# Completion signals for the two-part load of the transposed node features in the edge-list stage

A Trainium2 kernel in raw Bass, reviewed for correctness before it was run.

## The reference

~~~python
import numpy as np
import jax
import jax.numpy as jnp
def _softmax(x, axis=-1):
    return jax.nn.softmax(x, axis=axis)
def _gelu(x):
    return jax.nn.gelu(x, approximate=True)
def _silu(x):
    return jax.nn.silu(x)
def _sigmoid(x):
    return jax.nn.sigmoid(x)
def _layernorm(x, axis=-1, eps=1e-05):
    m = jnp.mean(x, axis=axis, keepdims=True)
    v = jnp.var(x, axis=axis, keepdims=True)
    return (x - m) / jnp.sqrt(v + eps)
def _scatter_add(tgt, idx, src, axis=0):
    return tgt.at[idx].add(src)
def _segment_sum(src, seg, n):
    return jax.ops.segment_sum(src, seg, n)
kernel_name = 'mk_gnn_resnorm_d4_gnn_r32_29bca6'
def setup_inputs(seed: int=0):
    np.random.seed(seed)
    _w = jnp.asarray
    def _rec_inputs():
        import jax
        import jax.numpy as jnp
        _gk = jax.random.key(seed)
        x = -0.0003713 + 1 * jax.random.normal(jax.random.fold_in(_gk, 1), (3125, 128), jnp.float32)
        src = jax.random.randint(jax.random.fold_in(_gk, 2), (100000,), 0, 3125, jnp.int32)
        dst = jnp.minimum((3125 * jax.random.uniform(jax.random.fold_in(_gk, 3), (100000,)) ** 2.0).astype(jnp.int32), 99999)
        _o = jnp.argsort(dst, stable=True)
        src = src[_o]
        dst = dst[_o]
        edge_attr_32 = 0.000189758 + 1.00013 * jax.random.normal(jax.random.fold_in(_gk, 12), (100000, 32), jnp.float32)
        edge_attr_64 = -5.3897e-05 + 0.999841 * jax.random.normal(jax.random.fold_in(_gk, 13), (100000, 64), jnp.float32)
        edge_weight = -0.000414295 + 0.999828 * jax.random.normal(jax.random.fold_in(_gk, 15), (100000,), jnp.float32)
        return (x, src, dst, edge_attr_32, edge_attr_64, edge_weight)
    x, src, dst, edge_attr_32, edge_attr_64, edge_weight = _rec_inputs()
    def _L0_gnn_setup():
        import jax, jax.numpy as jnp
        import numpy as np
        N = 3125
        E = 12500
        ND = 128
        ED = 64
        HD = 128
        EPS = 1e-05
        def _layernorm(x, g, b):
            m = x.mean(-1, keepdims=True)
            v = ((x - m) ** 2).mean(-1, keepdims=True)
            return (x - m) / jnp.sqrt(v + EPS) * g + b
        key = jax.random.key(seed)
        ks = jax.random.split(key, 16)
        def lin(k, fi, fo):
            s = 1.0 / np.sqrt(fi)
            kw, kb = jax.random.split(k)
            return (jax.random.uniform(kw, (fi, fo), jnp.float32, -s, s), jax.random.uniform(kb, (fo,), jnp.float32, -s, s))
        msg_w1, msg_b1 = lin(ks[3], 2 * ND + ED, HD)
        msg_w2, msg_b2 = lin(ks[4], HD, HD)
        upd_w1, upd_b1 = lin(ks[5], ND + HD, HD)
        upd_w2, upd_b2 = lin(ks[6], HD, ND)
        return {'node_feats': jax.random.normal(ks[0], (N, ND), jnp.float32), 'edge_feats': jax.random.normal(ks[1], (E, ED), jnp.float32), 'edge_index': jax.random.randint(ks[2], (2, E), 0, N, dtype=jnp.int32), 'msg_w1': msg_w1, 'msg_b1': msg_b1, 'ln1_g': jnp.ones((HD,), jnp.float32), 'ln1_b': jnp.zeros((HD,), jnp.float32), 'msg_w2': msg_w2, 'msg_b2': msg_b2, 'upd_w1': upd_w1, 'upd_b1': upd_b1, 'ln2_g': jnp.ones((HD,), jnp.float32), 'ln2_b': jnp.zeros((HD,), jnp.float32), 'upd_w2': upd_w2, 'upd_b2': upd_b2}
    _L0_gnn_all = _L0_gnn_setup()
    _L0_gnn_in = {k: v for k, v in _L0_gnn_all.items() if k in ('msg_w1', 'msg_b1', 'ln1_g', 'ln1_b', 'msg_w2', 'msg_b2', 'upd_w1', 'upd_b1', 'ln2_g', 'ln2_b', 'upd_w2', 'upd_b2')}
    del _L0_gnn_all
    def _L1_gnn_setup():
        import jax, jax.numpy as jnp
        import numpy as np
        N_NODES = 3125
        N_EDGES = 50000
        D_FEAT = 128
        key = jax.random.key(seed)
        k1, k2, k3, k4 = jax.random.split(key, 4)
        feat = jax.random.normal(k1, (N_NODES, D_FEAT), dtype=jnp.float32)
        edge_weight = jax.random.normal(k2, (N_EDGES,), dtype=jnp.float32)
        beta = jnp.ones((1,), dtype=jnp.float32)
        eps = jnp.zeros((1,), dtype=jnp.float32)
        src = jax.random.randint(k3, (N_EDGES,), 0, N_NODES, dtype=jnp.int64)
        dst = jax.random.randint(k4, (N_EDGES,), 0, N_NODES, dtype=jnp.int64)
        return {'feat': feat, 'edge_weight': edge_weight, 'beta': beta, 'eps': eps, 'src': src, 'dst': dst}
    _L1_gnn_all = _L1_gnn_setup()
    _L1_gnn_in = {k: v for k, v in _L1_gnn_all.items() if k in ('beta', 'eps')}
    del _L1_gnn_all
    def _L2_gnn_setup():
        import jax, jax.numpy as jnp
        import numpy as np
        N_NODES = 3125
        N_EDGES = 50000
        IN_DIM = 128
        OUT_DIM = 128
        EDGE_DIM = 32
        EPS = 1e-05
        def _layernorm(h, gamma, beta):
            mu = jnp.mean(h, axis=-1, keepdims=True)
            var = jnp.var(h, axis=-1, keepdims=True)
            return (h - mu) * jax.lax.rsqrt(var + EPS) * gamma + beta
        key = jax.random.key(seed)
        ks = jax.random.split(key, 10)
        hid = OUT_DIM * 2
        x = jax.random.normal(ks[0], (N_NODES, IN_DIM), dtype=jnp.float32)
        edge_index = jax.random.randint(ks[1], (2, N_EDGES), 0, N_NODES, dtype=jnp.int64)
        edge_attr = jax.random.normal(ks[2], (N_EDGES, EDGE_DIM), dtype=jnp.float32)
        W1 = jax.random.normal(ks[3], (IN_DIM + EDGE_DIM, hid), dtype=jnp.float32) / np.sqrt(IN_DIM + EDGE_DIM)
        b1 = jnp.zeros((hid,), jnp.float32)
        g1 = jnp.ones((hid,), jnp.float32)
        be1 = jnp.zeros((hid,), jnp.float32)
        W2 = jax.random.normal(ks[4], (hid, OUT_DIM), dtype=jnp.float32) / np.sqrt(hid)
        b2 = jnp.zeros((OUT_DIM,), jnp.float32)
        Wu = jax.random.normal(ks[5], (IN_DIM + OUT_DIM, OUT_DIM), dtype=jnp.float32) / np.sqrt(IN_DIM + OUT_DIM)
        bu = jnp.zeros((OUT_DIM,), jnp.float32)
        gu = jnp.ones((OUT_DIM,), jnp.float32)
        beu = jnp.zeros((OUT_DIM,), jnp.float32)
        return {'x': x, 'edge_index': edge_index, 'edge_attr': edge_attr, 'W1': W1, 'b1': b1, 'g1': g1, 'be1': be1, 'W2': W2, 'b2': b2, 'Wu': Wu, 'bu': bu, 'gu': gu, 'beu': beu}
    _L2_gnn_all = _L2_gnn_setup()
    _L2_gnn_in = {k: v for k, v in _L2_gnn_all.items() if k in ('W1', 'b1', 'g1', 'be1', 'W2', 'b2', 'Wu', 'bu', 'gu', 'beu')}
    del _L2_gnn_all
    def _L3_gnn_setup():
        import jax, jax.numpy as jnp
        import numpy as np
        N_NODES = 10000
        N_EDGES = 20000
        IN_CH = 128
        OUT_CH = 128
        key = jax.random.key(seed)
        k1, k2, k3, k4 = jax.random.split(key, 4)
        x = jax.random.normal(k1, (N_NODES, IN_CH), dtype=jnp.float32)
        edge_index = jax.random.randint(k2, (2, N_EDGES), 0, N_NODES, dtype=jnp.int64)
        bound = 1.0 / np.sqrt(2 * IN_CH)
        W = jax.random.uniform(k3, (OUT_CH, 2 * IN_CH), dtype=jnp.float32, minval=-bound, maxval=bound)
        b = jax.random.uniform(k4, (OUT_CH,), dtype=jnp.float32, minval=-bound, maxval=bound)
        return {'x': x, 'W': W, 'b': b, 'edge_index': edge_index}
    _L3_gnn_all = _L3_gnn_setup()
    _L3_gnn_in = {k: v for k, v in _L3_gnn_all.items() if k in ('W', 'b')}
    del _L3_gnn_all
    return {'x': x, 'src': src, 'dst': dst, 'edge_attr_32': edge_attr_32, 'edge_attr_64': edge_attr_64, 'edge_weight': edge_weight, 'L0_gnn_msg_w1': _L0_gnn_in['msg_w1'], 'L0_gnn_msg_b1': _L0_gnn_in['msg_b1'], 'L0_gnn_ln1_g': _L0_gnn_in['ln1_g'], 'L0_gnn_ln1_b': _L0_gnn_in['ln1_b'], 'L0_gnn_msg_w2': _L0_gnn_in['msg_w2'], 'L0_gnn_msg_b2': _L0_gnn_in['msg_b2'], 'L0_gnn_upd_w1': _L0_gnn_in['upd_w1'], 'L0_gnn_upd_b1': _L0_gnn_in['upd_b1'], 'L0_gnn_ln2_g': _L0_gnn_in['ln2_g'], 'L0_gnn_ln2_b': _L0_gnn_in['ln2_b'], 'L0_gnn_upd_w2': _L0_gnn_in['upd_w2'], 'L0_gnn_upd_b2': _L0_gnn_in['upd_b2'], 'L1_gnn_beta': _L1_gnn_in['beta'], 'L1_gnn_eps': _L1_gnn_in['eps'], 'L2_gnn_W1': _L2_gnn_in['W1'], 'L2_gnn_b1': _L2_gnn_in['b1'], 'L2_gnn_g1': _L2_gnn_in['g1'], 'L2_gnn_be1': _L2_gnn_in['be1'], 'L2_gnn_W2': _L2_gnn_in['W2'], 'L2_gnn_b2': _L2_gnn_in['b2'], 'L2_gnn_Wu': _L2_gnn_in['Wu'], 'L2_gnn_bu': _L2_gnn_in['bu'], 'L2_gnn_gu': _L2_gnn_in['gu'], 'L2_gnn_beu': _L2_gnn_in['beu'], 'L3_gnn_W': _L3_gnn_in['W'], 'L3_gnn_b': _L3_gnn_in['b']}
def reference(x, src, dst, edge_attr_32, edge_attr_64, edge_weight, L0_gnn_msg_w1, L0_gnn_msg_b1, L0_gnn_ln1_g, L0_gnn_ln1_b, L0_gnn_msg_w2, L0_gnn_msg_b2, L0_gnn_upd_w1, L0_gnn_upd_b1, L0_gnn_ln2_g, L0_gnn_ln2_b, L0_gnn_upd_w2, L0_gnn_upd_b2, L1_gnn_beta, L1_gnn_eps, L2_gnn_W1, L2_gnn_b1, L2_gnn_g1, L2_gnn_be1, L2_gnn_W2, L2_gnn_b2, L2_gnn_Wu, L2_gnn_bu, L2_gnn_gu, L2_gnn_beu, L3_gnn_W, L3_gnn_b):
    import jax
    import jax.numpy as jnp
    def _L0_gnn_ref(node_feats, edge_feats, edge_index, msg_w1, msg_b1, ln1_g, ln1_b, msg_w2, msg_b2, upd_w1, upd_b1, ln2_g, ln2_b, upd_w2, upd_b2):
        import jax, jax.numpy as jnp
        import numpy as np
        N = 3125
        E = 12500
        ND = 128
        ED = 64
        HD = 128
        EPS = 1e-05
        def _layernorm(x, g, b):
            m = x.mean(-1, keepdims=True)
            v = ((x - m) ** 2).mean(-1, keepdims=True)
            return (x - m) / jnp.sqrt(v + EPS) * g + b
        src, tgt = (edge_index[0], edge_index[1])
        src_bi = jnp.concatenate([src, tgt], 0)
        tgt_bi = jnp.concatenate([tgt, src], 0)
        ef_bi = jnp.concatenate([edge_feats, edge_feats], 0)
        mi = jnp.concatenate([node_feats[src_bi], node_feats[tgt_bi], ef_bi], 1)
        h = jax.nn.relu(_layernorm(mi @ msg_w1 + msg_b1, ln1_g, ln1_b)) @ msg_w2 + msg_b2
        agg = jax.ops.segment_sum(h, tgt_bi, num_segments=node_feats.shape[0])
        ui = jnp.concatenate([node_feats, agg], 1)
        upd = jax.nn.relu(_layernorm(ui @ upd_w1 + upd_b1, ln2_g, ln2_b)) @ upd_w2 + upd_b2
        return node_feats + upd
    def _L1_gnn_ref(feat, edge_weight, beta, eps, src, dst):
        import jax, jax.numpy as jnp
        import numpy as np
        N_NODES = 3125
        N_EDGES = 50000
        D_FEAT = 128
        n = feat.shape[0]
        norm = jnp.sqrt(jnp.sum(feat * feat, axis=-1, keepdims=True))
        norm_h = feat / jnp.maximum(norm, 1e-12)
        e = beta[0] * edge_weight
        seg_max = jax.ops.segment_max(e, src, num_segments=n)
        p = jnp.exp(e - seg_max[src])
        seg_sum = jax.ops.segment_sum(p, src, num_segments=n)
        p = p / seg_sum[src]
        msg = norm_h[src] * p[:, None]
        agg = jax.ops.segment_sum(msg, dst, num_segments=n)
        return (1.0 + eps[0]) * feat + agg
    def _L2_gnn_ref(x, edge_index, edge_attr, W1, b1, g1, be1, W2, b2, Wu, bu, gu, beu):
        import jax, jax.numpy as jnp
        import numpy as np
        N_NODES = 3125
        N_EDGES = 50000
        IN_DIM = 128
        OUT_DIM = 128
        EDGE_DIM = 32
        EPS = 1e-05
        def _layernorm(h, gamma, beta):
            mu = jnp.mean(h, axis=-1, keepdims=True)
            var = jnp.var(h, axis=-1, keepdims=True)
            return (h - mu) * jax.lax.rsqrt(var + EPS) * gamma + beta
        row, col = (edge_index[0], edge_index[1])
        msg_in = jnp.concatenate([x[row], edge_attr], axis=-1)
        h = msg_in @ W1 + b1
        h = jax.nn.gelu(_layernorm(h, g1, be1), approximate=False)
        msg = h @ W2 + b2
        agg = jax.ops.segment_sum(msg, col, num_segments=x.shape[0])
        u = jnp.concatenate([x, agg], axis=-1) @ Wu + bu
        u = jax.nn.gelu(_layernorm(u, gu, beu), approximate=False)
        return u + x
    def _L3_gnn_ref(x, W, b, edge_index):
        import jax, jax.numpy as jnp
        import numpy as np
        N_NODES = 10000
        N_EDGES = 20000
        IN_CH = 128
        OUT_CH = 128
        src, dst = (edge_index[0], edge_index[1])
        x_i = x[dst]
        x_j = x[src]
        feat = jnp.concatenate([x_i, x_j - x_i], axis=-1)
        msg = feat @ W.T + b
        out = jax.ops.segment_max(msg, dst, num_segments=x.shape[0])
        return jnp.where(jnp.isfinite(out), out, 0.0)
    edge_index = jnp.stack([src, dst])
    x = _layernorm(x + _L0_gnn_ref(x, edge_attr_64, edge_index, L0_gnn_msg_w1, L0_gnn_msg_b1, L0_gnn_ln1_g, L0_gnn_ln1_b, L0_gnn_msg_w2, L0_gnn_msg_b2, L0_gnn_upd_w1, L0_gnn_upd_b1, L0_gnn_ln2_g, L0_gnn_ln2_b, L0_gnn_upd_w2, L0_gnn_upd_b2), axis=-1)
    x = _layernorm(x + _L1_gnn_ref(x, edge_weight, L1_gnn_beta, L1_gnn_eps, src, dst), axis=-1)
    x = _layernorm(x + _L2_gnn_ref(x, edge_index, edge_attr_32, L2_gnn_W1, L2_gnn_b1, L2_gnn_g1, L2_gnn_be1, L2_gnn_W2, L2_gnn_b2, L2_gnn_Wu, L2_gnn_bu, L2_gnn_gu, L2_gnn_beu), axis=-1)
    x = _layernorm(x + _L3_gnn_ref(x, L3_gnn_W, L3_gnn_b, edge_index), axis=-1)
    return x
_drawn_inputs = setup_inputs
def setup_inputs(seed=0):
    import zlib
    import numpy as np
    out = dict(_drawn_inputs(seed))
    spreads = {'L0_gnn_ln1_g': (1.0, 0.2),
     'L0_gnn_ln1_b': (0.0, 0.411),
     'L0_gnn_ln2_g': (1.0, 0.2),
     'L0_gnn_ln2_b': (0.0, 0.363),
     'L2_gnn_b1': (0.0, 0.1),
     'L2_gnn_g1': (1.0, 0.2),
     'L2_gnn_be1': (0.0, 0.1),
     'L2_gnn_b2': (0.0, 0.1),
     'L2_gnn_bu': (0.0, 0.8),
     'L2_gnn_gu': (1.0, 0.2),
     'L2_gnn_beu': (0.0, 0.1)}
    factors = {'edge_attr_64': 3.768,
     'edge_weight': 6.197,
     'L0_gnn_msg_b1': 4.205,
     'L0_gnn_upd_b1': 55.77}
    for name, (base, spread) in spreads.items():
        noise = np.random.default_rng([zlib.crc32(name.encode()), seed]).standard_normal(out[name].shape)
        drawn = base * np.exp(spread * noise) if base else spread * noise
        out[name] = jnp.asarray(drawn.astype(out[name].dtype))
    for name, factor in factors.items():
        out[name] = (out[name] * factor).astype(out[name].dtype)
    return out
~~~

## The kernel before

This version failed with a semaphore race:

~~~text
SemaphoreRace: PE (I-7500) waits for semaphore $107 lw0 >= 16, which can be met by SP (I-55) (incremented it to 16) and also by SP (I-56) (incremented it to 32): on hardware the wait may pass after either.
~~~

Parts that the change does not touch are left out, as marked.

~~~python
import concourse.bass as bass
from concourse import mybir
from contextlib import ExitStack
from dataclasses import dataclass
from typing import Callable
P = 128
N = 3125
NBLK = 25
NPAD = NBLK * P
DUMMY = NPAD - 1
E = 100000
NCH = 784
EP = NCH * P
CB = 4
C2 = 2 * CB
C4 = 4 * CB
NBAT = NCH // CB
NG = NBAT // 2
GE = 2 * CB * P
TR = NPAD + P
KT = 4
XW = 132
KD = 8
BIG = 3.0e38
MASK = 2.0 ** 120
MAGIC = float(0x5f3759df)
EPS = 1e-5
RS = 11
NOB = 8
HALF = ((0, 12), (12, NBLK))
# ... lines 31 to 33 left out
ALU = mybir.AluOpType
ACT = mybir.ActivationFunctionType
AX = mybir.AxisListType.X
# ... lines 37 to 44 left out
class Signals:
    def __init__(self, nc, ctx):
        self.nc, self.ctx, self.sems, self.count = nc, ctx, {}, {}
    def one(self, name):
        return self.ctx.enter_context(self.nc.semaphore(name))
# ... lines 50 to 65 left out
class Halves:
# ... lines 67 to 70 left out
    def one(self, h, fn, says=None):
# ... lines 72 to 74 left out
        if says is None:
            ins.then_inc(self.own.sem, self.own.up())
            self.done[h] = (self.own.sem, self.own.n)
        else:
            ins.then_inc(says.of(h), 1)
            self.done[h] = (says.of(h), says.at(h))
# ... lines 81 to 90 left out
class Arena:
# ... lines 92 to 95 left out
    def get(self, *shape, dt=F32):
        n = 1
        for s in shape:
            n *= s
        w = n if dt != BF16 else (n + 1) // 2
        w = (w + 7) // 8 * 8
        assert self.at + w <= self.words, (self.at, w)
# ... lines 103 to 124 left out
def rsqrt_op(e, j, v, rs, h, a, last=None):
# ... lines 126 to 132 left out
    if j % 3 == 0:
        return e.tensor_tensor(a, a, h, ALU.mult)
    out = rs if last is None or j < RS - 1 else last
    return e.scalar_tensor_tensor(out=out, in0=a, scalar=1.5, in1=rs, op0=ALU.add, op1=ALU.mult)
def build(nc, A, out):
    with ExitStack() as ctx:
        S = Signals(nc, ctx)
        one, take = S.one, S.take
        def sb(name, shape, dt=F32):
            return ctx.enter_context(nc.sbuf_tensor(name, [P] + shape, dt))
        def dram(name, shape, dt=F32):
            return nc.dram_tensor(name, shape, dt).ap()
        AW = 40400
        arena = Arena(sb("arena", [AW]), AW)
        PS = ctx.enter_context(nc.psum_tensor("PS", [P, 4096], F32))
# ... lines 148 to 209 left out
        PN = PS[:, 0:NPAD].rearrange("p (b f) -> p b f", f=P)
# ... lines 211 to 222 left out
        def center(e, w, n, parts, c, says=None):
# ... lines 224 to 229 left out
            if says is None:
                ins.then_inc(own.sem, own.up())
                e.wait_ge(own.sem, own.n)
            else:
                ins.then_inc(says, 1)
        def turn(e, src, a, b):
# ... lines 236 to 243 left out
        def per_edge(t):
            return t.rearrange("(p j) -> p j", j=NCH)
        v_ = vec[:, :, :]
        unsorted = {}
        def edge_lists():
            w1 = A["L0_gnn_msg_w1"]
            dI = arena.get(NCH, dt=I32)
            dP = arena.get(NCH, dt=I32)
            dPf = arena.get(NCH)
            sI = arena.get(NCH, dt=I32)
            wI = arena.get(NCH)
            dFt = arena.get(NCH)
            sFt = arena.get(NCH)
            kt = arena.get(NCH)
            kb = arena.get(NCH, dt=BF16)
            nb = arena.get(NCH, dt=BF16)
            dC = arena.get(NCH, dt=I32)
            sampI = arena.get(NCH, dt=I32)
            sampB = arena.get(NCH)
            xT = arena.get(NBLK, P)
            big = arena.get(NBLK, 2 * P)
            mark = arena.at
            junk = [arena.get(NCH) for _ in range(2)]
            loI, hiI = arena.get(NCH, dt=I32), arena.get(NCH, dt=I32)
            d0B, rel, out_w = arena.get(NG), arena.get(NG, 8), arena.get(NG, 8)
            arena.at = mark
            NW = 16
            KW = EP // NW
            keyI = arena.get(NCH, dt=I32)
            eI = arena.get(NCH, dt=I32)
            rk = arena.get(NCH)
            rank = arena.get(NCH)
            rankI = arena.get(NCH, dt=I32)
            neg1 = arena.get(1)
            mark = arena.at
            keys = arena.get(KW)
            jk = arena.get(KW, dt=BF16)
            arena.at = mark
            J = 14
            NQ = NCH // J
            FW = 99
            R = [arena.get(J, FW) for _ in range(2)]
            O = [arena.get(J * P) for _ in range(2)]
            rows = arena.get(3, 7, P)
            s_const, s_dve, s_pe = [one(n) for n in ("s_const", "s_dve", "s_pe")]
            ld_w, ld_first, ld_x, ld_d, ld_m, st = [take(n, t, 1, 16) for n, t in (
                ("le", 2), ("ls", 1), ("lw", 2), ("ld", 2), ("lt", 11), ("so", 8))]
            by_dve = {n: k + 1 for k, n in enumerate(("w1", "first", "part", "sorted", "conv", "masks", "ow"))}
            by_pe = {n: k + 1 for k, n in enumerate(("total", "owp"))}
            GT = [(b, min(2, NBLK - b)) for b in range(0, NBLK, 2)]
            tb, te, counted = take("C", len(GT)), take("t", len(GT)), take("V", NBLK - KD)
            f_iota, f_key, f_l, f_k, f_cnt, f_loop, f_rank, f_end = [
                one(n) for n in ("f_iota", "f_key", "f_l", "f_k", "f_cnt", "f_loop", "f_rank", "f_end")]
            f_a, f_b, f_s = [take(n, NQ, 2, c) for n, c in (("f_a", 16), ("f_b", 16), ("f_s", 16 * J))]
            f_c, f_ls, f_t, f_o, f_w = [take(n, NQ, m, c) for n, m, c in (
                ("f_a", 2, 16), ("f_ls", 1, 1), ("f_t", 1, 1), ("f_o", 1, 1), ("f_w", 2, 32))]
            f_own = Count(one("f_own"))
            f_rows, f_col, f_first = take("lk", 3, 1, 16), take("T", 2), take("r", 1)
            def is_unsorted(e, name):
                e.wait_ge(s_dve, by_dve["sorted"])
                unsorted[name] = e.value_load(flag[0:1, 1:2], min_val=0, max_val=EP)
                return e.If(unsorted[name] > 0)
            def sort_sp(e):
                e.wait_ge(f_key, 1)
                e.dma_start(keyR.rearrange("(p j) -> p j", j=NCH), keyI).then_inc(f_l, 16)
                e.wait_ge(f_l, 16)
                for w in range(NW):
                    e.wait_ge(f_cnt, w + 1)
                    e.dma_start(keys.bitcast(I32), row(keyR[w * KW:(w + 1) * KW], KW)).then_inc(f_k, 16)
                e.wait_ge(f_rank, 1)
                with nc.allow_non_contiguous_dma(reason="edge features beside each other"):
                    for q in range(NQ):
                        j0, r = q * J, R[q % 2]
                        if q >= 2:
                            e.wait_ge(f_s.of(q - 2), f_s.at(q - 2))
                        e.dma_start(r[:, :, 0:64], A["ea64"].rearrange("(p j) f -> p j f", j=NCH)[:, j0:j0 + J, :]
                                    ).then_inc(f_a.of(q), 16)
                        e.dma_start(r[:, :, 64:96], A["ea32"].rearrange("(p j) f -> p j f", j=NCH)[:, j0:j0 + J, :]
                                    ).then_inc(f_b.of(q), 16)
                for q in (NQ - 2, NQ - 1):
                    e.wait_ge(f_s.of(q), f_s.at(q))
                e.dma_start(srt[0:1, 0:1], neg1[0:1, :]).then_inc(f_l, 16)
                for q in range(NQ):
                    if q >= 2:
                        e.wait_ge(f_t.of(0), f_t.at(q - 2))
                    e.dma_start(R[q % 2], Rs[q * J * P:(q + 1) * J * P, :].rearrange("(j p) f -> p j f", p=P)
                                ).then_inc(f_c.of(q), 16)
                    if q >= 1:
                        o, c0 = O[(q - 1) % 2], (q - 1) * J * P
                        e.wait_ge(f_o.of(0), f_o.at(q - 1))
                        e.dma_start(eTs[:, c0:c0 + J * P], o[0:96, :]).then_inc(f_w.of(q - 1), 16)
                        e.dma_start(srt[:, 1 + c0:1 + c0 + J * P], o[96:99, :]).then_inc(f_w.of(q - 1), 16)
# ... lines 336 to 392 left out
                e.wait_ge(f_own.sem, f_own.n)
                for b in range(KD, NBLK):
                    e.tensor_scalar(junk[0], sampB, nodeid[:, b:b + 1], 0.0, ALU.is_le, ALU.add,
                                    accum_out=small[:, 0, b:b + 1]).then_inc(f_own.sem, f_own.up())
                    e.wait_ge(f_own.sem, f_own.n)
                e.tensor_scalar(small[:, 0, KD:NBLK], small[:, 0, KD:NBLK], 2.0, -float(NCH), ALU.mult, ALU.add
                                ).then_inc(f_own.sem, f_own.up())
                e.wait_ge(f_own.sem, f_own.n)
            def sort_pe(e):
                e.wait_ge(te.of(0), te.at(len(GT) - 1))
                for q in range(NQ):
                    e.wait_ge(f_c.of(q), f_c.at(q))
                    if q >= 1:
                        e.wait_ge(f_o.of(0), f_o.at(q - 1))
                    for j in range(J):
                        ins = e.transpose(PS[0:FW, j * P:(j + 1) * P], R[q % 2][:, j, :], ident[:, :])
                    ins.then_inc(f_t.of(0), 1)
                e.wait_ge(f_rows.of(0), f_rows.at(2))
                e.wait_ge(f_o.of(0), f_o.at(NQ - 1))
                for i in range(3):
                    for t in range(7):
                        o = 1024 * i + 112 * t + (64 if t >= 4 else 0)
                        ins = e.transpose(PS[:, o:o + 112], rows[0:112, i, t, :], ident[0:112, 0:112])
                ins.then_inc(f_col.of(0), 1)
                e.wait_ge(f_first.of(0), f_first.at(0))
                e.matmul(PS[:, 3072:3584], onesF[0:1, :], dstF[0:1, 0:512], start=True, stop=True)
                e.matmul(PS[:, 3584:3856], onesF[0:1, :], dstF[0:1, 512:784], start=True, stop=True).then_inc(f_col.of(0), 1)
            def sort_pool(e):
                e.iota(eI, [[1, NCH]], base=0, channel_multiplier=NCH).then_inc(f_iota, 1)
                e.wait_ge(f_rank, 1)
                for q in range(NQ):
                    j0, r = q * J, R[q % 2]
                    e.wait_ge(f_a.of(q), f_a.at(q))
                    e.wait_ge(f_b.of(q), f_b.at(q))
                    e.wait_ge(f_ls.of(0), f_ls.at(q))
                    for j in range(J):
                        e.indirect_dma_start(out=Rs, out_offset=at_rows(rankI[:, j0 + j:j0 + j + 1]),
                                             in_=r[:, j, :], in_offset=None).then_inc(f_s.of(q), 16)
                e.wait_ge(f_end, 64)
            def sp(e):
                for h in range(2):
                    e.dma_start(W1ab[:, h * P:(h + 1) * P], w1[h * P:(h + 1) * P, :]).then_inc(ld_w.of(0), 16)
                e.dma_start(sampI, row(A["dstC"][0, :], NCH)).then_inc(ld_first.of(0), 16)
                for h, (a, b) in enumerate(HALF):
                    e.dma_start(xT[:, a:b, :], A["xT"][:, a * P:b * P].rearrange("p (b n) -> p b n", n=P)
                                ).then_inc(ld_x.of(0), 16)
                e.dma_start(dI, per_edge(A["dst"][1:EP + 1])).then_inc(ld_d.of(0), 16)
                e.dma_start(dP, per_edge(A["dst"][0:EP])).then_inc(ld_d.of(0), 16)
                e.dma_start(sI, per_edge(A["src"])).then_inc(ld_m.of(0), 16)
                e.dma_start(wI, per_edge(A["edge_weight"])).then_inc(ld_m.of(0), 16)
                e.dma_start(beta[:, :], row(A["L1_gnn_beta"], 1)).then_inc(ld_m.of(0), 16)
                e.dma_start(We[0:64, 0:P], w1[2 * P:2 * P + 64, :]).then_inc(ld_m.of(0), 16)
                e.dma_start(We[64:65, 0:P], A["L0_gnn_msg_b1"].rearrange("(a n) -> a n", a=1)).then_inc(ld_m.of(0), 16)
                e.dma_start(srcI[:, :], A["srcC"][:, :]).then_inc(ld_m.of(0), 16)
                e.dma_start(dC, A["dstC"][:, :]).then_inc(ld_m.of(0), 16)
                e.dma_start(eF[:, :], A["ewC"][:, :]).then_inc(ld_m.of(0), 16)
                e.dma_start(cols[:, 0:1], A["L0_gnn_ln1_g"].rearrange("(n a) -> n a", a=1)).then_inc(ld_m.of(0), 16)
                e.dma_start(cols[:, 1:2], A["L0_gnn_ln1_b"].rearrange("(n a) -> n a", a=1)).then_inc(ld_m.of(0), 16)
                e.dma_start(epsc[:, :], row(A["L1_gnn_eps"], 1)).then_inc(ld_m.of(0), 16)
                stored = T0[0:NPAD, :].rearrange("(b p) d -> p b d", p=P)
                a, b = HALF[0]
                e.wait_ge(te.of(0), te.at(b // 2 - 1))
                e.dma_start(stored[:, a:b, :], big[:, a:b, :]).then_inc(st.of(0), 16)
                with is_unsorted(e, "sp"):
                    sort_sp(e)
                a, b = HALF[1]
                e.wait_ge(te.of(0), te.at(len(GT) - 1))
                e.dma_start(stored[:, a:b, :], big[:, a:b, :]).then_inc(st.of(0), 16)
                e.wait_ge(s_dve, by_dve["conv"])
                e.dma_start(per_edge(dF), dFt).then_inc(st.of(0), 16)
                e.dma_start(per_edge(sF), sFt).then_inc(st.of(0), 16)
                e.dma_start(per_edge(wF), wI).then_inc(st.of(0), 16)
                e.wait_ge(s_dve, by_dve["masks"])
                e.dma_start(per_edge(keepR), kb).then_inc(st.of(0), 16)
                e.dma_start(per_edge(negR), nb).then_inc(st.of(0), 16)
                e.wait_ge(s_const, 10)
                e.dma_start(T0[NPAD:TR, :].rearrange("p (a n) -> p a n", n=P), bc(zrow[:, 0:P], 2)).then_inc(st.of(0), 16)
                e.wait_ge(st.of(0), st.at(7))
            def pe(e):
                e.wait_ge(s_const, 8)
                e.wait_ge(s_dve, by_dve["w1"])
                for g, (b, n) in enumerate(GT):
                    e.wait_ge(ld_x.of(0), ld_x.at(0 if b < HALF[0][1] else 1))
                    if g >= 7:
                        e.wait_ge(te.of(0), te.at(g - 7))
                    for k in range(n):
                        ins = e.matmul(bank(g % 7)[:, k * 2 * P:(k + 1) * 2 * P], xT[:, b + k, :], W1ab[:, :],
                                       start=True, stop=True)
                    ins.then_inc(tb.of(0), 1)
                    if g == 7:
                        e.wait_ge(s_dve, by_dve["part"])
                        e.matmul(PS[:, 3584:3585], onesF[:, :], kt[:, 0:1], start=True, stop=True).then_inc(s_pe, 1)
                with is_unsorted(e, "pe"):
                    sort_pe(e)
                e.wait_ge(s_dve, by_dve["ow"])
                e.matmul(PS[:, 4000:4001], onesF[:, :], small[:, 13, 0:1], start=True, stop=True).then_inc(s_pe, 1)
            def dve(e):
                e.wait_ge(ld_w.of(0), ld_w.at(1))
                center(e, W1ab[:, 0:P], P, P, 0)
                center(e, W1ab[:, P:2 * P], P, P, 1, s_dve)
                e.wait_ge(s_const, 8)
                e.tensor_scalar(minus[:, :], nodeid[:, :], -1.0, None, ALU.mult)
                e.tensor_scalar(half[:, :], nodeid[:, :], 0.5, None, ALU.add)
                e.wait_ge(ld_first.of(0), ld_first.at(0))
                e.tensor_copy(sampB, sampI).then_inc(s_dve, 1)
                e.wait_ge(ld_d.of(0), ld_d.at(1))
                e.tensor_copy(dFt, dI)
                e.tensor_copy(dPf, dP).then_inc(own.sem, own.up())
                e.wait_ge(own.sem, own.n)
                e.tensor_tensor(kb, dPf, dFt, ALU.is_gt).then_inc(own.sem, own.up())
                e.wait_ge(own.sem, own.n)
                e.tensor_reduce(kt[:, 0:1], kb, AX, ALU.add).then_inc(s_dve, 1)
                e.wait_ge(ld_m.of(0), ld_m.at(10))
                e.tensor_copy(sFt, sI)
                e.wait_ge(s_pe, by_pe["total"])
                e.tensor_copy(flag[:, 1:2], PS[:, 3584:3585]).then_inc(s_dve, 1)
                center(e, We[0:65, 0:P], P, 65, 2)
                e.tensor_copy(We[0:65, P:2 * P], We[0:65, 0:P])
                with is_unsorted(e, "dve"):
                    sort_dve(e)
                e.tensor_scalar(wI, wI, beta[:, 0:1], None, ALU.mult).then_inc(s_dve, 1)
                e.tensor_tensor(kt, dFt, dPf, ALU.is_equal).then_inc(own.sem, own.up())
                e.wait_ge(own.sem, own.n)
                e.tensor_copy(kb, kt)
                e.tensor_scalar(nb, kt, -1.0, BIG, ALU.add, ALU.mult).then_inc(s_dve, 1)
                e.tensor_copy(dstF[:, :], dC)
                e.tensor_copy(d0B, sampB.rearrange("p (g c) -> p g c", c=8)[:, :, 0]).then_inc(own.sem, own.up())
                e.wait_ge(own.sem, own.n)
# ... lines 521 to 593 left out
        def edge_rows(e, n0, n, t, c0, sem):
            src = A["ea64T"] if n == 64 else A["ea32T"]
            with e.If(unsorted["sp"] > 0):
                e.dma_start(t, eTs[n0:n0 + n, c0:c0 + GE]).then_inc(sem, 16)
            with e.Else():
                e.dma_start(t, src[:, c0:c0 + GE]).then_inc(sem, 16)
        def L0_edges():
            meet = new_stage()
            NR = 8
            ND = 3
# ... lines 604 to 610 left out
            OT = [arena.get(CB * P) for _ in range(2)]
            r1, r2 = bank(2), [arena.get(CB, P) for _ in range(2)]
            s1 = [arena.get(CB * P) for _ in range(2)]
            OR = [arena.get(C2, P) for _ in range(2)]
# ... lines 615 to 630 left out
            OL = arena.get(C2, P)
            OH = arena.get(C2, NBLK)
            fst = arena.get(C2)
            RH = arena.get(C2, 2, NBLK)
            DM = [arena.get(C2 + 1, NBLK) for _ in range(2)]
            DS = [arena.get(C2 + 1, NBLK) for _ in range(2)]
            DX = arena.get(C2 + 1, NBLK)
# ... lines 638 to 640 left out
            gx = take("gx", NBAT, 1, 16 * CB)
            ld_e, ld_s, ld_w, ld_d = [take(n, NG, 3, 16) for n in ("le", "ls", "lw", "ld")]
            ld_k, ld_t = take("lk", NG, 4, 16), take("lt", NG, 4, 32)
            so = take("so", NBAT, 2, 16)
            tab = take("tb", NCH, KT, 16)
            ok, C, t_, S1, V, S2, S3, S4, sq, ex, OTd, D, Da = [take(n, NBAT) for n in (
# ... lines 647 to 651 left out
            s_ub = one("s_ub")
            st_zero, st_back, ld_x = take("stT", KT, 1, 16), take("ldw", 2, 1, 16), take("n_x", 1, 1, 16)
            node, sub_at, ld_sub = take("foldP", 1), take("foldA", 2), [take("ends0", 8, 1, 16), take("ends1", 17, 1, 16)]
            last = arena.get(P)
            sub = [s1[b // 4][:, b % 4 * P:b % 4 * P + P] for b in range(8)] + [
                OR[b // 8 - 1][:, b % 8, :] for b in range(8, 24)] + [last]
            def sp_rows(e, b):
# ... lines 659 to 665 left out
                if b >= 6:
                    e.wait_ge(S2.of(0), S2.at(b - 5))
                e.dma_start(wR[g % 3], grow(wF, g)).then_inc(ld_w.of(g), 16)
                if b >= 6:
                    e.wait_ge(OTd.of(0), OTd.at(b - 5))
                e.dma_start(dR[g % 3], grow(dF, g)).then_inc(ld_d.of(g), 16)
                if b >= 8:
                    e.wait_ge(scan.of(0), scan.at(b - 7))
# ... lines 674 to 688 left out
            def sp(e):
                meet(e)
                for i in range(NBAT + 7):
# ... lines 692 to 699 left out
                    if i == KT + 1:
                        e.dma_start(xn[:, :, :], A["x"].rearrange("(b p) d -> p b d", p=P)).then_inc(ld_x.of(0), 16)
                    if i == 14:
                        sp_node_counts(e)
# ... lines 704 to 706 left out
                    if b >= 0:
                        e.wait_ge(O_.of(0), O_.at(b))
                        e.dma_start(H0[b * CB * P:(b + 1) * CB * P, :].rearrange("(p c) f -> p c f", p=P), Ob[b % 2]
                                    ).then_inc(so.of(b), 16)
                for b in (NBAT - 2, NBAT - 1):
                    e.wait_ge(so.of(b), so.at(b))
                e.wait_ge(st_back.of(0), st_back.at(1))
                e.wait_ge(ld_x.of(0), ld_x.at(0))
            def pe_T(e, b):
                if b >= 1:
# ... lines 717 to 806 left out
            def dve_rs(e, b, j):
                g = b // 2
                v, r = var[g % 3], rst[g % 3]
                if j == 0:
                    e.wait_ge(sq.of(0), sq.at(b))
                    ins = e.tensor_scalar(v, v, 1.0 / P, EPS, ALU.mult, ALU.add)
                else:
                    e.wait_ge(rs.of(0), rs.at(g * (RS + 1) + j - 1))
                    ins = rsqrt_op(e, j - 1, v, r, nh_, na_)
                ins.then_inc(rs.of(0), 1)
            def dve_S2(e, b):
# ... lines 818 to 823 left out
                if b % 2 == 0:
                    e.wait_ge(ld_w.of(g), ld_w.at(g))
                for k in range(RS + 1):
                    if rooted and k >= 1:
# ... lines 828 to 863 left out
            def dve_OT(e, b):
                g, h0 = b // 2, b % 2 * CB * P
                if b % 2 == 0:
                    e.wait_ge(ld_d.of(g), ld_d.at(g))
                e.tensor_scalar(OT[b % 2], dR[g % 3][:, h0:h0 + CB * P], wcol[:, g:g + 1], None, ALU.is_equal
                                ).then_inc(OTd.of(0), 1)
            def dve_scan(e, b):
# ... lines 871 to 876 left out
                e.tensor_tensor_scan(s1[b % 2], kR[g % 4][:, h0:h0 + CB * P], r1,
                                     s1[(b - 1) % 2][:, CB * P - 1:CB * P] if b else 0.0, ALU.mult, ALU.add
                                     ).then_inc(scan.of(0), 1)
            def dve_sub(e, h, b0, b1):
# ... lines 881 to 974 left out
            def act_O(e, b):
# ... lines 976 to 978 left out
                if b >= 2:
                    e.wait_ge(so.of(b - 2), so.at(b - 2))
                e.activation(flat(OR[b % 2]), PS[:, 2048:3072], ACT.Copy).then_inc(O_.of(0), 1)
            def act_Da(e, b):
# ... lines 983 to 1048 left out
            def pool_sub(e, b0, b1):
                dFc = dF.rearrange("(s i) -> s i", i=P)
                for b in range(b0, b1):
                    e.indirect_dma_start(out=sub[b], out_offset=None, in_=dFc,
                                         in_offset=at_rows(small[:, 1, :].bitcast(I32)[:, b:b + 1])
                                         ).then_inc(ld_sub[0 if b < 8 else 1].of(0), 16)
            def pool(e):
                meet(e)
# ... lines 1057 to 1099 left out
        def dve_sums(e, p, src, junk, k, square, sums, u):
            p.start(0, sums.of(0), sums.at(u))
            if square:
                p.one(1, lambda s: e.tensor_tensor(junk[:, s, :], src[:, s, :], src[:, s, :], ALU.mult))
            p.one(1, lambda s: e.tensor_reduce(small[:, k, s], (junk if square else src)[:, s, :], AX, ALU.add))
        def act_sums(e, src, junk, k, func, asked, sums, u):
            e.wait_ge(asked.of(0), asked.at(u))
# ... lines 1107 to 1132 left out
        def L0_nodes_L1_table():
            meet = new_stage()
            tX = arena.get(NBLK, XW)
            F, Y, Z = [arena.get(NBLK, P) for _ in range(3)]
            tb = [arena.get(NBLK, XW) for _ in range(KT)]
            xT, aT, Tb, xb = [arena.get(NBLK, P) for _ in range(4)]
            w2T, b2r, wM = arena.get(P), arena.get(P), arena.get(P)
            ld_w, st_T = take("ldw", 9, 1, 16), take("stT", 2, 1, 16)
            tbl = [one(f"tbl{k}") for k in range(KT)]
            ends = Ends()
# ... lines 1143 to 1147 left out
            def sp(e):
                meet(e)
                e.dma_start(wA[:, 0:P], A["L0_gnn_msg_w2"][:, :]).then_inc(ld_w.of(0), 16)
                e.dma_start(wA[:, P:2 * P], A["L0_gnn_upd_w2"][:, :]).then_inc(ld_w.of(0), 16)
                e.dma_start(wB[:, 0:P], A["L0_gnn_upd_w1"][0:P, :]).then_inc(ld_w.of(0), 16)
                e.dma_start(wB[:, P:2 * P], A["L0_gnn_upd_w1"][P:2 * P, :]).then_inc(ld_w.of(0), 16)
                for i, n in ((4, "L0_gnn_msg_b2"), (5, "L0_gnn_ln2_g"), (6, "L0_gnn_ln2_b")):
                    e.dma_start(cols[:, i:i + 1], A[n].rearrange("(n a) -> n a", a=1)).then_inc(ld_w.of(0), 16)
                for i, n in ((1, "L0_gnn_upd_b1"), (4, "L0_gnn_upd_b2")):
                    e.dma_start(v_[:, i, 0:P], row(A[n], P)).then_inc(ld_w.of(0), 16)
                for k in range(KT):
                    e.dma_start(tb[k], tabs[k][0:NPAD, :].rearrange("(b p) d -> p b d", p=P)).then_inc(tbl[k], 16)
# ... lines 1160 to 1182 left out
            def dve(e):
                meet(e)
                e.wait_ge(ld_w.of(0), ld_w.at(8))
                center(e, wB[:, 0:P], P, P, 0)
                center(e, wB[:, P:2 * P], P, P, 1, ready.of(0))
# ... lines 1188 to 1255 left out
        def back_pe(e, b, nh, psB, s, scan, B, O_):
# ... lines 1257 to 1264 left out
            ins.then_inc(B.of(0), 1)
        def back_act(e, b, psB, Ob, B, O_, so):
            e.wait_ge(B.of(0), B.at(b))
            n = len(Ob)
            if b >= n:
                e.wait_ge(so.of(b - n), so.at(b - n))
            e.activation(flat(Ob[b % n]), psB[b % len(psB)], ACT.Copy).then_inc(O_.of(0), 1)
        def back_sp(e, b, H, Ob, O_, so):
            e.wait_ge(O_.of(0), O_.at(b))
            e.dma_start(H[b * CB * P:(b + 1) * CB * P, :].rearrange("(p c) f -> p c f", p=P), Ob[b % len(Ob)]
                        ).then_inc(so.of(b), 16)
        def last_stores(e, so, n=NOB):
            for b in range(NBAT - n, NBAT):
                e.wait_ge(so.of(b), so.at(b))
        def scan_dve(e, b, nh, src, s, kR, ld_k, scan, B, op0, op1, init):
            g, h0, n = b // 2, (b % 2) * CB * P, len(s)
# ... lines 1281 to 1286 left out
            for h in range(nh):
                ins = e.tensor_tensor_scan(s[b % n][:, h, :], kR[g % 6][:, h0:h0 + CB * P], src[h],
                                           s[(b - 1) % n][:, h, CB * P - 1:CB * P] if b else init, op0, op1)
            ins.then_inc(scan.of(0), 1)
        def rows_load(e, b, kR, R, ld_k, scan):
# ... lines 1292 to 1295 left out
        def edge_gather(e, b, T_tab, dst, gs, k=None):
            k = b if k is None else k
            for c in range(CB):
                e.indirect_dma_start(out=dst[:, c, :], out_offset=None, in_=T_tab,
                                     in_offset=at_rows(srcI[:, CB * b + c:CB * b + c + 1])).then_inc(gs.of(k), 16)
        class Picks:
            def __init__(self, M, lag, rows_ps, act_share):
# ... lines 1303 to 1311 left out
                self.d2 = [arena.get(CB * P) for _ in range(4)]
                self.ld = take("ls", self.n, 2, 16)
                self.oh, self.ohA = take("S1", len(self.on_dve) * self.n), take("V", len(self.on_act) * self.n)
                self.squared = take("S4", len(self.on_act) * self.n)
# ... lines 1316 to 1318 left out
            def turn(self, i):
                return (i // self.M, i % self.M) if 0 <= i < self.M * self.n else (None, None)
            def sp_row(self, e, i):
                at = [j for j in range(self.n) if max(0, self.M * j + self.lag - 3) == i]
                for j in at:
# ... lines 1324 to 1327 left out
                    e.dma_start(self.sR[j % 2], row(sF[b * CB * P:(b + 1) * CB * P], CB * P)
                                ).then_inc(self.ld.of(j), 16)
            def pe_spread(self, e, i):
                n = len(self.sB)
                j, off = divmod(i - self.lag + n - 1, self.M)
                if off or not 0 <= j < self.n:
                    return
                e.wait_ge(self.ld.of(j), self.ld.at(j))
                if j >= n:
                    e.wait_ge(self.oh.of(0), self.oh.at(len(self.on_dve) * (j - n + 1) - 1))
                e.matmul(self.sB[j % n], onesF[0:1, :], self.sR[j % 2][0:1, :], start=True, stop=True
                         ).then_inc(self.spread.of(0), 1)
            def pe_wait(self, e, j, n):
                if n in self.on_act:
                    e.wait_ge(self.ohA.of(0), self.ohA.at(len(self.on_act) * j + self.on_act.index(n)))
                else:
                    e.wait_ge(self.oh.of(0), self.oh.at(len(self.on_dve) * j + self.on_dve.index(n)))
            def dve_onehot(self, e, i):
# ... lines 1346 to 1356 left out
            def act_onehot(self, e, i):
# ... lines 1358 to 1360 left out
                if s == 0:
                    e.wait_ge(self.ld.of(j), self.ld.at(j))
                    if j >= 2:
                        e.wait_ge(self.picked.of(0), self.picked.at(j - 2))
# ... lines 1365 to 1374 left out
        def L1_edges():
            meet = new_stage()
            NR = 8
            NO = 5
            NC = 4
# ... lines 1380 to 1383 left out
            G = [arena.get(CB, XW) for _ in range(NR)]
# ... lines 1385 to 1396 left out
            ld_k = take("lk", NG, 6, 16)
            ld_q = take("le", NG, NC, 16)
            so = take("so", NBAT, NO, 16)
            st_q = take("sS", NG, NC, 32)
            pmd, ex, D, T, scan, B, O_ = [take(n, NBAT) for n in ("S3", "ex", "D", "T", "scan", "B", "O")]
            c1, r1, c2, c3 = [take(n, NG) for n in ("c1", "r1", "c2", "c3")]
            cutA, cutD, summed, first = take("sq", 2), take("t", 2), take("C", 2 * pk.n), take("r", pk.n)
            def rows_of(b):
                return G[turn_of[b] % NR] if b in turn_of else Gp[b // pk.M % 2]
            def cut_load(e, g):
                sl = slice(256 * g, 256 * g + 256)
# ... lines 1408 to 1418 left out
            def sp(e):
                meet(e)
                for i in range(NBAT + 10):
# ... lines 1422 to 1425 left out
                    if 0 <= i - 10 < NBAT:
                        back_sp(e, i - 10, H1, Ob, O_, so)
                    if 0 <= i - 8 < NBAT and i % 2 == 0:
                        cut_store(e, (i - 8) // 2)
                last_stores(e, so, NO)
                for g in range(NG - NC, NG):
                    e.wait_ge(st_q.of(g), st_q.at(g))
# ... lines 1433 to 1470 left out
            def dve_less(e, b):
                g_ = rows_of(b)
                if b in turn_of:
                    e.wait_ge(gs.of(turn_of[b]), gs.at(turn_of[b]))
                else:
                    e.wait_ge(summed.of(0), summed.at(2 * (b // pk.M) + 1))
                e.tensor_tensor(pm[b % 4], eF[:, CB * b:CB * b + CB], g_[:, :, P], ALU.subtract).then_inc(pmd.of(0), 1)
# ... lines 1478 to 1517 left out
            def act(e):
# ... lines 1519 to 1522 left out
                for i in range(NBAT + 9):
# ... lines 1524 to 1527 left out
                    if 0 <= i - 9 < NBAT:
                        back_act(e, i - 9, [bank(3)], Ob, B, O_, so)
                    b = i - 3
                    if 0 <= b < NBAT:
# ... lines 1532 to 1545 left out
        def L1_nodes_L2_table():
# ... lines 1547 to 1550 left out
            Y = arena.get(NBLK, P)
            ld_w, st_T = take("ldw", 10, 1, 16), take("stT", 1, 1, 16)
            ends = Ends()
            asked, sums = take("asked", 2), take("sums", 2)
            n_X, n_x, n_xT = take("n_X", 2), take("n_x", 2), take("n_xT", 2)
            n_tab, n_big = take("n_tab", 2), take("n_big", 2)
            def sp(e):
                meet(e)
                W1 = A["L2_gnn_W1"]
                e.dma_start(W1ab[:, :], W1[0:P, :]).then_inc(ld_w.of(0), 16)
                e.dma_start(wD[:, :], row(A["L2_gnn_b1"], 2 * P)).then_inc(ld_w.of(0), 16)
                e.dma_start(wA[:, 0:P], A["L2_gnn_W2"][0:P, :]).then_inc(ld_w.of(0), 16)
                e.dma_start(wA[:, P:2 * P], A["L2_gnn_W2"][P:2 * P, :]).then_inc(ld_w.of(0), 16)
                for k in range(4):
                    e.dma_start(wC[32 * k:32 * k + 32, :], W1[P:P + 32, :]).then_inc(ld_w.of(0), 16)
                with nc.allow_non_contiguous_dma(reason="a gain a feature"):
                    for i, n in enumerate(("L2_gnn_g1", "L2_gnn_be1")):
                        e.dma_start(cols[:, 2 * i:2 * i + 2], A[n].rearrange("(h n) -> n h", n=P),
                                    allow_slow_non_contiguous=True).then_inc(ld_w.of(0), 16)
                stored = T2.rearrange("(b p) d -> p b d", p=P)
                e.wait_ge(n_big.of(0), n_big.at(1))
# ... lines 1572 to 1586 left out
            def dve(e):
# ... lines 1588 to 1590 left out
                e.tensor_scalar(Z, xn[:, :, :], small[:, 0, 0:1], None, ALU.mult).then_inc(own.sem, own.up())
                e.wait_ge(ld_w.of(0), ld_w.at(9))
                center(e, W1ab[:, :], 2 * P, P, 0)
                center(e, wC[:, :], 2 * P, P, 1)
# ... lines 1595 to 1630 left out
        def L2_edges():
            meet = new_stage()
            NR = 14
            G = [arena.get(CB, 2 * P) for _ in range(NR)]
# ... lines 1635 to 1647 left out
            ld_k = take("lk", NG, 6, 16)
            ld_e = take("le", NG, 3, 16)
            so = take("so", NBAT, NOB, 16)
            C, t_, sq, D, T, r_, W, scan, B, O_ = [take(n, NBAT) for n in (
# ... lines 1652 to 1769 left out
        def L2_nodes_L3_table():
# ... lines 1771 to 1781 left out
            def sp(e):
                meet(e)
                e.dma_start(wB[:, 0:P], A["L2_gnn_Wu"][0:P, :]).then_inc(ld_w.of(0), 16)
                e.dma_start(wB[:, P:2 * P], A["L2_gnn_Wu"][P:2 * P, :]).then_inc(ld_w.of(0), 16)
                e.dma_start(wC[:, 0:P], A["WaT"][:, :]).then_inc(ld_w.of(0), 16)
                e.dma_start(wD[:, 0:P], A["WbT"][:, :]).then_inc(ld_w.of(0), 16)
                e.dma_start(cols[:, 4:5], A["L2_gnn_b2"].rearrange("(n a) -> n a", a=1)).then_inc(ld_w.of(0), 16)
                for i, n in ((1, "L2_gnn_bu"), (2, "L2_gnn_gu"), (3, "L2_gnn_beu"), (4, "L3_gnn_b")):
                    e.dma_start(v_[:, i, 0:P], row(A[n], P)).then_inc(ld_w.of(0), 16)
                stored = T3.rearrange("(b p) d -> p b d", p=P)
                for h, (a, b) in enumerate(HALF):
# ... lines 1793 to 1813 left out
            def dve(e):
                meet(e)
                e.wait_ge(ld_w.of(0), ld_w.at(8))
                center(e, wB[:, 0:P], P, P, 0)
                center(e, wB[:, P:2 * P], P, P, 1, ready.of(0))
# ... lines 1819 to 1870 left out
        def L3_edges():
            meet = new_stage()
            NR = 9
            Z = arena.get(NBLK, P)
# ... lines 1875 to 1877 left out
            G = [arena.get(CB, P) for _ in range(NR)]
# ... lines 1879 to 2038 left out
def kernel(**inputs):
# ... lines 2040 to 2052 left out
    W = a.pop("L3_gnn_W")
# ... lines 2054 to 2060 left out
    for name, v in arrays.items():
        feed[f"in_{name}"] = np.ascontiguousarray(v)
        A[name] = nc.dram_tensor(f"in_{name}", v.shape, mybir.dt.from_np(v.dtype), kind="ExternalInput").ap()
    out = nc.dram_tensor("out_x", (N, P), F32, kind="ExternalOutput").ap()
# ... lines 2065 to 2068 left out
~~~

## The change

The edge-list stage loads the transposed node features in two parts, so that TensorE can start on the first twelve blocks while the other thirteen are still arriving. The change gives each part its own completion semaphore. `ld_x` is now taken over two semaphores of the `lw` family. The load of part `h` raises `ld_x.of(h)`, and each matmul group waits only for the part that holds its blocks.

~~~diff
--- before.py
+++ after.py
@@ -285,10 +285,11 @@
             R = [arena.get(J, FW) for _ in range(2)]
             O = [arena.get(J * P) for _ in range(2)]
             rows = arena.get(3, 7, P)
             s_const, s_dve, s_pe = [one(n) for n in ("s_const", "s_dve", "s_pe")]
-            ld_w, ld_first, ld_x, ld_d, ld_m, st = [take(n, t, 1, 16) for n, t in (
-                ("le", 2), ("ls", 1), ("lw", 2), ("ld", 2), ("lt", 11), ("so", 8))]
+            ld_w, ld_first, ld_d, ld_m, st = [take(n, t, 1, 16) for n, t in (
+                ("le", 2), ("ls", 1), ("ld", 2), ("lt", 11), ("so", 8))]
+            ld_x = take("lw", 2, 2, 16)
             by_dve = {n: k + 1 for k, n in enumerate(("w1", "first", "part", "sorted", "conv", "masks", "ow"))}
             by_pe = {n: k + 1 for k, n in enumerate(("total", "owp"))}
             GT = [(b, min(2, NBLK - b)) for b in range(0, NBLK, 2)]
             tb, te, counted = take("C", len(GT)), take("t", len(GT)), take("V", NBLK - KD)
@@ -434,9 +435,9 @@
                     e.dma_start(W1ab[:, h * P:(h + 1) * P], w1[h * P:(h + 1) * P, :]).then_inc(ld_w.of(0), 16)
                 e.dma_start(sampI, row(A["dstC"][0, :], NCH)).then_inc(ld_first.of(0), 16)
                 for h, (a, b) in enumerate(HALF):
                     e.dma_start(xT[:, a:b, :], A["xT"][:, a * P:b * P].rearrange("p (b n) -> p b n", n=P)
-                                ).then_inc(ld_x.of(0), 16)
+                                ).then_inc(ld_x.of(h), 16)
                 e.dma_start(dI, per_edge(A["dst"][1:EP + 1])).then_inc(ld_d.of(0), 16)
                 e.dma_start(dP, per_edge(A["dst"][0:EP])).then_inc(ld_d.of(0), 16)
                 e.dma_start(sI, per_edge(A["src"])).then_inc(ld_m.of(0), 16)
                 e.dma_start(wI, per_edge(A["edge_weight"])).then_inc(ld_m.of(0), 16)
@@ -471,9 +472,10 @@
             def pe(e):
                 e.wait_ge(s_const, 8)
                 e.wait_ge(s_dve, by_dve["w1"])
                 for g, (b, n) in enumerate(GT):
-                    e.wait_ge(ld_x.of(0), ld_x.at(0 if b < HALF[0][1] else 1))
+                    h = int(b >= HALF[0][1])
+                    e.wait_ge(ld_x.of(h), ld_x.at(h))
                     if g >= 7:
                         e.wait_ge(te.of(0), te.at(g - 7))
                     for k in range(n):
                         ins = e.matmul(bank(g % 7)[:, k * 2 * P:(k + 1) * 2 * P], xT[:, b + k, :], W1ab[:, :],
~~~

## The check

The check is the build for the chip, then a run in the instruction-level simulator with its race detector on. The run must end, and the outputs must be finite and agree with the reference within bounds. The ways it can end:

A. it passes
B. a data race: two accesses to the same memory (SBUF, PSUM or DRAM) that nothing orders, a PSUM bank conflict among them
C. a semaphore race: a wait that different increments can meet, or an increment or clear that is not ordered with a wait and can change what the wait sees
D. deadlock or hang: instructions wait on each other for ever, whether the build finds the cycle, the simulator stops, or the run times out
E. NaN or inf turns up in an output or on the way
F. wrong values: finite, but they differ from the reference by more than the check allows
G. a read of memory that was never written or still holds another tile's data, or an access out of bounds
H. the build refuses the kernel: no space, an operand or instruction that the hardware rules do not allow, or a check of the builder such as low-precision accumulation
I. the chip stops the program with an error

## The review, before the run

**The reported race.** Before the change, both `xT` loads raised `lw0` by 16 and PE waited for `lw0 >= 16`. Both loads are issued back to back by SP. The Trainium skill's page "DMA: Bandwidth & Descriptors" says that a DMA's 16 counts come from engines that finish independently. Two transfers in flight on one semaphore can therefore reach 16 before either has landed. That is the message shown.

After the change, `ld_x = take("lw", 2, 2, 16)` spreads two items over two semaphores. The load in `enumerate(HALF)` raises `ld_x.of(h)`, so `lw0` and `lw1` each get exactly one increment of 16 in this stage. PE waits on `ld_x.of(h)` for `ld_x.at(h)`, one increment on each. No other increment in the stage can meet either wait.

**Group to half.** `GT` starts at b = 0, 2, ..., 24, and `HALF` is (0,12) and (12,25). Group 5 reads blocks 10 and 11, so h = 0. Group 6 starts at 12, so h = 1. Group 12 reads block 24 alone. No group straddles the cut, so every `xT[:, b + k, :]` is covered by its wait. Waiting repeatedly on a value already reached is harmless.

**Other DMA semaphores of the stage.**
- `ld_w` has two loads and is waited for at `at(1)`, the full total.
- `ld_first` has one load.
- `ld_d` has two loads and is waited for at `at(1)`.
- `ld_m` has eleven loads by count (`sI`, `wI`, `beta`, two `We`, `srcI`, `dC`, `eF`, two `cols`, `epsc`) and is waited for at `at(10)`.
- `st` has eight stores (two halves of T0, `dF`, `sF`, `wF`, `keepR`, `negR`, the T0 tail) and only `at(7)` is waited for.

None has the partial-total pattern of the old `ld_x`.

**Reuse of the name.** `L0_edges` takes `lw` again with three semaphores. `lw1` now enters that stage with one increment behind it, and `lw0` with one instead of two. This is safe if `take` keeps its starting value per semaphore or `new_stage` resets them. Those lines are not shown, but `le` and `ld` already go from one semaphore to three in the same way, with `le0` at 32 and `le1` at 0. An uneven start is therefore not new.

SP's later `lw` loads come after `meet(e)`. If that meets all engines, PE's waits are already past. `lw1` is a semaphore that `L0_edges` needed anyway, so the total does not grow.

Within `L0_edges`, load g on `lw` waits for `S2.at(b - 5)`. That is after DVE has waited for load g−3 on the same semaphore. The reuse is ordered.

**PSUM and the stores of `big`.** PE rotates through `bank(g % 7)` and waits for `te.at(g - 7)` from g = 7. The one-column sum uses column 3584, in bank 7, outside the rotation. SP stores blocks 0 to 11 after `te.at(5)`, which is groups 0 to 5, and the rest after `te.at(12)`. This assumes that one engine raises `te`; the visible DVE code does not.

**Deadlock.** PE at g = 7 needs `s_dve` at 3. DVE gets there from `s_const` and from `ld_w`, `ld_first` and `ld_d`, three groups of loads issued before SP's first wait. SP then waits for six evacuations and for `sorted`, which needs `s_pe` at 1. PE raises that at g = 7 without needing SP again. There is no cycle.

**Values and space.** No tile, shape or arithmetic changed. `dst` is sorted by the input code, so the sorting branch should not run.

**Least trust.** The old race came in the first stage, so the message says nothing of what follows. `gx = take("gx", NBAT, 1, 16 * CB)` puts every batch's gathers on one semaphore, and the waits that keep two batches apart are in lines left out. The other visible rings and groups (`so`, `ld_sub`, `tbl`) follow the discipline, so the old `ld_x` looks like an isolated slip.

Chances: A 0.80, B 0.04, C 0.07, D 0.03, E 0.01, F 0.02, G 0.01, H 0.01, I 0.01.

Forecast: A

## The result

The version deadlocked.

~~~text
DeadlockException: Deadlock detected!
simulate(): machine quiescent with 10 timeline(s) still parked — deadlock:
  core 0 I-35312: parked on SemWait { wait: SyncWait { sync_type: semaphore, id: 137, ant_name: Some("r0"), wait_mode: sem_ge_imm, wait_value: Some(2), wait_reg: None }, receive_overhead_ns: 11 }
  core 0 I-52648: parked on SemWait { wait: SyncWait { sync_type: semaphore, id: 136, ant_name: Some("T0"), wait_mode: sem_ge_imm, wait_value: Some(3), wait_reg: None }, receive_overhead_ns: 8 }
  core 0 I-52649: parked on DeviceAcquire { device: Engine { engine: Activation, component: WAIT_STAGE }, role: OTHER, parts: DeviceParts { mask: 65535, mode: 0 } }
  core 0 I-52651: parked on DeviceAcquire { device: Engine { engine: Activation, component: WAIT_STAGE }, role: OTHER, parts: DeviceParts { mask: 65535, mode: 0 } }
  core 0 I-52652: parked on DeviceAcquire { device: Engine { engine: Activation, component: WAIT_STAGE }, role: OTHER, parts: DeviceParts { mask: 65535, mode: 0 } }
  core 0 I-52653: parked on DeviceAcquire { device: Engine { engine: Activation, component: WAIT_STAGE }, role: OTHER, parts: DeviceParts { mask: 65535, mode: 0 } }
  core 0 I-52655: parked on DeviceAcquire { device: Engine { engine: Activation, component: WAIT_STAGE }, role: OTHER, parts: DeviceParts { mask: 65535, mode: 0 } }
  core 0 I-69645: parked on SemWait { wait: SyncWait { sync_type: semaphore, id: 136, ant_name: Some("T0"), wait_mode: sem_ge_imm, wait_value: Some(3), wait_reg: None }, receive_overhead_ns: 8 }
  core 0 I-722: parked on SemWait { wait: SyncWait { sync_type: semaphore, id: 177, ant_name: Some("O0"), wait_mode: sem_ge_imm, wait_value: Some(1), wait_reg: None }, receive_overhead_ns: 0 }
  core 0 I-8552: parked on SemWait { wait: SyncWait { sync_type: semaphore, id: 175, ant_name: Some("scan0"), wait_mode: sem_ge_imm, wait_value: Some(1), wait_reg: None }, receive_overhead_ns: 12 }
  Core 0: ACT waits for PE, PE waits for DVE, DVE waits for ACT.
  The program has branches, so an instruction said to be still to come may never run.
  Core 0: ACT is stuck at I-52648 (Activation, kernel.py:974): T0 (Sem136) is 1 and must be >= 3. PE I-8560 (Matmult, kernel.py:725) would add 1, but comes 8 instructions after I-8552, where PE is stuck; 750 more instructions would add to it.
  Core 0: PE is stuck at I-8552 (EventSemaphore, just before kernel.py:725): scan0 (Sem175) is 0 and must be >= 1. DVE I-35313 (TensorScalarPtr, kernel.py:879) would add 1, but comes 1 instruction after I-35312, where DVE is stuck; 783 more instructions would add to it.
[cut]
~~~

## The repair

A later version passed the same check. Against the failing version:

~~~diff
--- before.py
+++ after.py
@@ -293,19 +293,19 @@
             by_pe = {n: k + 1 for k, n in enumerate(("total", "owp"))}
             GT = [(b, min(2, NBLK - b)) for b in range(0, NBLK, 2)]
             tb, te, counted = take("C", len(GT)), take("t", len(GT)), take("V", NBLK - KD)
             f_iota, f_key, f_l, f_k, f_cnt, f_loop, f_rank, f_end = [
                 one(n) for n in ("f_iota", "f_key", "f_l", "f_k", "f_cnt", "f_loop", "f_rank", "f_end")]
             f_a, f_b, f_s = [take(n, NQ, 2, c) for n, c in (("f_a", 16), ("f_b", 16), ("f_s", 16 * J))]
             f_c, f_ls, f_t, f_o, f_w = [take(n, NQ, m, c) for n, m, c in (
                 ("f_a", 2, 16), ("f_ls", 1, 1), ("f_t", 1, 1), ("f_o", 1, 1), ("f_w", 2, 32))]
             f_own = Count(one("f_own"))
-            f_rows, f_col, f_first = take("lk", 3, 1, 16), take("T", 2), take("r", 1)
+            f_rows, f_col, f_first = take("f_b", 3, 1, 16), take("f_t", 2), take("f_o", 1)
             def is_unsorted(e, name):
                 e.wait_ge(s_dve, by_dve["sorted"])
                 unsorted[name] = e.value_load(flag[0:1, 1:2], min_val=0, max_val=EP)
                 return e.If(unsorted[name] > 0)
             def sort_sp(e):
                 e.wait_ge(f_key, 1)
                 e.dma_start(keyR.rearrange("(p j) -> p j", j=NCH), keyI).then_inc(f_l, 16)
                 e.wait_ge(f_l, 16)
                 for w in range(NW):
~~~

## Why

**The fault.** It is an old line that the change leaves alone:

`f_rows, f_col, f_first = take("lk", 3, 1, 16), take("T", 2), take("r", 1)`

In the lines shown, `f_col` is raised only in `sort_pe`, twice, and `sort_pe` is called only under `with is_unsorted(e, "pe")`. All visible use of `f_rows` is inside the branch too; the raises of `f_rows` and `f_first` are in lines left out. The families `lk`, `T` and `r` are not private to that branch. `L0_edges` takes `lk` again, and `L1_edges` takes all three.

The waits compare with constants (`sem_ge_imm`) fixed at build time. Each later take of a name evidently starts from what earlier takes have used up. The three takes run at build time whether or not the branch will run, so they book 2 increments on `T0`, 1 on `r0` and 48 on `lk0`. The drawn `dst` is sorted, so at run time the branch is skipped and those increments never come.

**The numbers.** The first waits of the next stage that the message prints fit those amounts:
- `T0`: 2 + 1 = 3, the printed wait of ACT.
- `r0`: 1 + 1 = 2, the printed wait of DVE.
- `scan0` and `O0`, families for which no take in the skipped branch is visible, are waited for at 1.

`T0` stands at 1. Had the branch run, its two increments alone would have brought it to 2. A normal earlier wait for 2 could not have passed either, so 3 reads as the first wait of the stage.

**The cycle, in code order on each engine.**
- PE has raised `T0` once. It stands at I-8552, waiting for `scan0 >= 1`. Its next raise of `T0`, I-8560, lies 8 instructions behind that wait.
- DVE stands at I-35312, waiting for `r0 >= 2`. The first raise of `scan0`, I-35313, is the next instruction.
- ACT stands at I-52648, waiting for `T0 >= 3`. The tool says that DVE waits for ACT, so the raise of `r0` that DVE needs lies behind this wait.

So ACT waits for PE, PE for DVE, and DVE for ACT. With the right constants ACT would need `T0 >= 1`, already met, and DVE `r0 >= 1`. The timeline at I-722 waits for `O0`, which `act_O` raises on ACT. It is held up by the cycle and is no part of it.

**The change under review.** It gave each `xT` load its own semaphore. The run now gets past the first stage and no longer reports that race. The earlier run stopped at I-7500, so this deadlock could not show there.

**The repair.** It is one line. `f_rows`, `f_col` and `f_first` move to `f_b`, `f_t` and `f_o`, which are already taken for the sorter. When the branch is skipped, every visible increment and wait on those names is skipped together, so no outside wait is raised. When it runs, the second takes continue the counts of the first ones. This cures the cause. It does not silence a check, and nothing in the repair is unrelated.

**Not settled.** The body of `take` and the L0 lines that take `T` and `r` are left out. The message is cut before it gives the value of `r0` or the ACT instruction that would raise it. By the same arithmetic the first `lk0` wait would ask for 64 where one load gives 16; no printed line shows it. The sorting branch itself was not run here.

## On a chip

Yes, the kernel would hang: the wait values are constants in the instructions and the missing increments sit in a branch that sorted input skips on hardware too. The Trainium skill's page "Debugging Trainium Hangs" lists unsatisfiable semaphore waits as a cause of kernel hangs, and such an execution ends in a timeout. No chip run is shown.

## The review in hindsight

The review closed the `xT` race correctly but missed the deadlock. The step that fell short is "This is safe if `take` keeps its starting value per semaphore". For `lw` it holds, since those loads run unconditionally. Where a later wait builds on carried counts, every booked increment must also happen at run time, and the review compared only unconditional loads (`le`, `ld`, `lw`).

Under "Values and space" it wrote "so the sorting branch should not run", and did not join the two. Joined, they ask which names the branch books that are used outside it.

The answer was printed: `take("lk", 3, 1, 16), take("T", 2), take("r", 1)`, against `ld_k, ld_t = take("lk", NG, 4, 16), take("lt", NG, 4, 32)` in `L0_edges`, and `"T"` and `take("r", pk.n)` for `first` in `L1_edges`. The other sorter signals visible carry `f_` names, so these three stood out. `edge_rows` shows the safe form, raising the same `sem` in both arms.

The deadlock paragraph ended with "There is no cycle" after tracing the first stage only. Under "Least trust" the review did note that the old race says nothing of what follows, but it looked there at `gx`, not at the values carried across the branch.

## What to carry to other kernels

Where wait values are constants counted at build time, list every increment that sits under a runtime branch, and for each wait outside the branch on the same semaphore check that its count is right whichever way the branch goes. Names reused from stage to stage carry the skipped counts into code far away. When a change removes the first failure of a run, review the stages behind it as code not yet run. In a deadlock message, a stage's first wait that asks for more than the raises that have run can account for is a clue: look for a skipped path that holds the difference.
